# A change to a kernel

A Trainium2 kernel in Tile for eight cores. Each change is traced through the code before it is run; then its result is given, and at the end why.

## The inputs

From the reference program:

~~~python
kernel_name = 'mk_seq_preln_d1_jaxref_r4_102af7'
~~~

The reference program's inputs, by name, type and shape, before any split over the cores:

~~~text
L0_attn_x: bfloat16 [8, 512, 256]
L0_attn_qkv_w: bfloat16 [768, 256]
L0_attn_out_w: bfloat16 [256, 256]
L0_ffn_w1_w: bfloat16 [1024, 256]
L0_ffn_w1_s: bfloat16 [1024]
L0_ffn_w2_w: bfloat16 [1024, 256]
L0_ffn_w2_s: bfloat16 [1024]
L0_ffn_h1_w: bfloat16 [1024, 1024]
L0_ffn_h1_s: bfloat16 [1024]
L0_ffn_h2_w: bfloat16 [1024, 1024]
L0_ffn_h2_s: bfloat16 [1024]
L0_ffn_w3_w: bfloat16 [256, 1024]
L0_ffn_w3_s: bfloat16 [256]
~~~

## The kernel

This version passes the check below. Lines that stand in the diff are not repeated here, as marked.

~~~python
import numpy as np
import concourse.bass as bass
import concourse.tile as tile
# ... lines 4 to 9 stand in the diff
def input_shard_spec():
    return {
        "L0_attn_x": (ALL, None, None),
        "L0_ffn_w1_w": (ALL, None),
        "L0_ffn_w1_s": (ALL,),
        "L0_ffn_w2_w": (ALL, None),
        "L0_ffn_w2_s": (ALL,),
        "L0_ffn_h1_w": (ALL, None),
        "L0_ffn_h1_s": (ALL,),
        "L0_ffn_h2_w": (ALL, None),
        "L0_ffn_h2_s": (ALL,),
        "L0_ffn_w3_w": (None, ALL),
    }
def _constants():
    import ml_dtypes
    ident = np.eye(128, dtype=np.float32)
    perm = np.zeros((128, 256), np.float32)
    for h in range(8):
        for d in range(16):
            perm[16 * h + d, 32 * h + d] = 1.0
        for i in range(8):
            perm[16 * h + 2 * i + 1, 32 * h + 16 + 2 * i] = -1.0
            perm[16 * h + 2 * i, 32 * h + 16 + 2 * i + 1] = 1.0
    p = np.arange(128)
    jm = ((p[:, None] // 32 == p[None, :] // 32) & (p[:, None] % 16 == p[None, :] % 16)).astype(np.float32)
    diag = (p[:, None] <= p[None, :]).astype(np.float32)
    prev = (p[:, None] >= p[None, :]).astype(np.float32)
    prev0 = np.maximum(prev, (p[:, None] < 4).astype(np.float32))
    inv = (1.0 / np.float32(10000.0) ** (np.arange(0, 16, 2, dtype=np.float32) / np.float32(16))).astype(np.float32)
    ang = (np.arange(512, dtype=np.float32)[None, :] * inv[p % 8][:, None]).astype(np.float32)
    trig = np.where((p % 32 < 16)[:, None], np.cos(ang), np.sin(ang)).astype(np.float32)
    t, h = np.arange(4), np.arange(16)
    km = (4 * t[None, :, None] + p[:, None, None] // 32 == h[None, None, :]).astype(np.float32)
    km = np.repeat(km[..., None], 4, 3).reshape(128, 256)
# ... lines 44 to 50 stand in the diff
    out = outs[0]
    x = ins["L0_attn_x"]
    c1, c2 = _constants()
    c1_d = nc.inline_tensor(c1, name="const_first")
    c2_d = nc.inline_tensor(c2, name="const_second")
    groups = [list(range(8))]
    from contextlib import ExitStack
    with ExitStack() as es:
        sb = es.enter_context(tc.sbuf_pool(name="sb", bufs=1))
        wk = es.enter_context(tc.sbuf_pool(name="wk", bufs=2))
        pS = es.enter_context(tc.psum_pool(name="pS", bufs=2))
        pO = es.enter_context(tc.psum_pool(name="pO", bufs=2))
        pG = es.enter_context(tc.psum_pool(name="pG", bufs=2))
        def big(name):
            return pS.tile([128, 2, 512], F32, name=name, tag="s")
        def one(name, shape=(128, 512), dt=F32):
            return pG.tile(list(shape), dt, name=name, tag="g")
        def acc(name, shape=(128, 512), dt=F32):
            return pO.tile(list(shape), dt, name=name, tag="o")
# ... lines 70 to 141 stand in the diff
        hA = sb.tile([128, 8, 512], BF, name="hA")
        hB = sb.tile([128, 8, 512], BF, name="hB")
        hC = sb.tile([128, 8, 512], BF, name="hC")
        ob = sb.tile([128, 4, 256], BF, name="ob")
        send1 = sb.tile([128, 4, 128], BF, name="send1")
        send2 = sb.tile([128, 8, 128], BF, name="send2")
        send3 = sb.tile([128, 10, 128], BF, name="send3")
# ... lines 149 to 236 stand in the diff
            nc.tensor.matmul(ps[:], lhsT=sel, rhs=v1[:, 0, :, :].rearrange("p h d -> p (h d)"), start=True, stop=True)
            nc.vector.tensor_tensor(out=vg[:], in0=ps[:], in1=vmask, op=ALU.mult)
        def globals_p():
            ps = one("pg", (64, 256))
# ... lines 241 to 321 stand in the diff
                ps = big("ph")
                for j in range(2):
                    for kt in range(8):
                        nc.tensor.matmul(ps[:, j, 0:n], lhsT=ev[:, 2 * mp + j, kt, :], rhs=src[:, kt, tok], start=kt == 0, stop=kt == 7)
                nc.scalar.activation(out=dst[:, 2 * mp : 2 * mp + 2, tok], in_=ps[:, :, 0:n], func=ACT.Gelu)
        def last(hf):
            for t in (2 * hf, 2 * hf + 1):
                ps = one("pl", (128, 256))
                for kt in range(8):
# ... lines 331 to 353 stand in the diff
        layer(every3, hB, hC, slice(256, 512))
        last(1)
        allo = sb.tile([128, 8, 1024], BF, name="allo")
        with tc.collective(replica_groups=groups, shared_outs=[allo[:]], sems=1) as cc:
            inc = cc.remote_dma_broadcast_einops(allo[:], ob[:].rearrange("p a b -> p (a b)"), remote_sem=cc.sems[0], repeat="R p f -> S p R f")
            cc.wait_inc(cc.sems[0], inc, acquire=[allo[:]])
        for r in range(8):
            eng = nc.sync if r % 2 else nc.scalar
            eng.dma_start(out=out[r].rearrange("(t p) e -> p t e", p=128), in_=allo[:, r, :].rearrange("p (t e) -> p t e", t=4))
~~~

## The check

Each version is built for the chip and then run in the instruction-level simulator with its race detector on. The run must end, and the outputs must be finite and agree with the reference within bounds. A version can fail by a data race, a semaphore race, a deadlock, NaN or inf, wrong values, a read of memory that it has not written, or a refusal by the build. The simulator fills memory that was never written with NaN and refuses most reads of bytes that still belong to an earlier tile. Tile gives a tile its slot at its first write; tiles of one tag take their slots in the order in which the code first writes them, while other ready work may be reordered; a deadlock over slots is found when the kernel is built.

## Change 1, to the kernel above

~~~diff
--- before.py
+++ after.py
@@ -4,6 +4,8 @@
 from concourse import mybir
 BF = mybir.dt.bfloat16
 F32 = mybir.dt.float32
+I32 = mybir.dt.int32
+E = mybir.EngineType
 ACT = mybir.ActivationFunctionType
 ALU = mybir.AluOpType
 ALL = ("core_a", "core_b", "hbm")
@@ -44,7 +46,8 @@
     vm = np.repeat((p[:, None] // 4 == h[None, :]).astype(np.float32)[..., None], 17, 2).reshape(128, 272)
     sel = (p[:, None] == (np.arange(64) % 4)[None, :]).astype(np.float32)
     first = np.concatenate([ident, perm * 0.25, perm], 1)
-    second = np.concatenate([trig, jm, diag, prev0, diag, prev, diag, prev, diag, km, vm, sel], 1)
+    ones = np.ones((128, 128), np.float32)
+    second = np.concatenate([trig, jm, diag, prev0, diag, prev, diag, prev, diag, km, vm, sel, ones], 1)
     return first.astype(ml_dtypes.bfloat16), second.astype(ml_dtypes.bfloat16)
 def kernel(tc, ins, outs):
     nc = tc.nc
@@ -70,72 +73,59 @@
         k1 = sb.tile([128, 640], BF, name="k1")
         xt = sb.tile([128, 4, 256], BF, name="xt")
         wq = sb.tile([128, 6, 256], BF, name="wq")
-        k2 = sb.tile([128, c2.shape[1]], BF, name="k2")
+        k2 = sb.tile([128, 640], BF, name="k2")
+        k3 = sb.tile([128, c2.shape[1] - 640], BF, name="k3")
         w12 = sb.tile([128, 2, 256], BF, name="w12")
         h1n = sb.tile([128, 1024], BF, name="h1n")
         h2n = sb.tile([128, 1024], BF, name="h2n")
         w3n = sb.tile([128, 2, 128], BF, name="w3n")
-        scl = sb.tile([128, 6], BF, name="scl")
+        scl = sb.tile([128, 4], BF, name="scl")
+        scl3 = sb.tile([128, 2], BF, name="scl3")
         wo = sb.tile([128, 2, 256], BF, name="wo")
         xr = x[0].rearrange("(t p) e -> p t e", p=128)
         wqr = ins["L0_attn_qkv_w"].rearrange("(t p) e -> p t e", p=128)
         nc.sync.dma_start(out=xt[:, 0:2, :], in_=xr[:, 0:2, :])
         nc.scalar.dma_start(out=k1[:], in_=c1_d[:, :])
         nc.sync.dma_start(out=wq[:, 0:4, :], in_=wqr[:, 0:4, :])
-        nc.scalar.dma_start(out=k2[:, 0:640], in_=c2_d[:, 0:640])
+        nc.scalar.dma_start(out=k2[:], in_=c2_d[:, 0:640])
         nc.sync.dma_start(out=xt[:, 2:4, :], in_=xr[:, 2:4, :])
         nc.sync.dma_start(out=wq[:, 4:6, :], in_=wqr[:, 4:6, :])
+        for i, n in enumerate(["w1_s", "w2_s", "h1_s", "h2_s"]):
+            nc.gpsimd.dma_start(out=scl[:, i : i + 1], in_=ins["L0_ffn_" + n].rearrange("(p o) -> p o", o=1))
+        nc.sync.dma_start(out=k3[:], in_=c2_d[:, 640:])
         nc.sync.dma_start(out=w12[:, 0, :], in_=ins["L0_ffn_w1_w"][:, :])
         nc.sync.dma_start(out=w12[:, 1, :], in_=ins["L0_ffn_w2_w"][:, :])
-        nc.gpsimd.dma_start(out=h1n[:], in_=ins["L0_ffn_h1_w"][:, :])
-        for i, n in enumerate(["w1_s", "w2_s", "h1_s", "h2_s"]):
-            nc.gpsimd.dma_start(out=scl[:, i : i + 1], in_=ins["L0_ffn_" + n].rearrange("(p o) -> p o", o=1))
-        nc.sync.dma_start(out=k2[:, 640:], in_=c2_d[:, 640:])
+        nc.sync.dma_start(out=h1n[:], in_=ins["L0_ffn_h1_w"][:, :])
         nc.sync.dma_start(out=h2n[:], in_=ins["L0_ffn_h2_w"][:, :])
         nc.sync.dma_start(out=w3n[:], in_=ins["L0_ffn_w3_w"].rearrange("(t p) e -> p t e", p=128))
-        nc.sync.dma_start(out=scl[:, 4:6], in_=ins["L0_ffn_w3_s"].rearrange("(t p) -> p t", p=128))
+        nc.sync.dma_start(out=scl3[:], in_=ins["L0_ffn_w3_s"].rearrange("(t p) -> p t", p=128))
         nc.sync.dma_start(out=wo[:], in_=ins["L0_attn_out_w"].rearrange("(t p) e -> p t e", p=128))
         ident = k1[:, 0:128]
         perms = [k1[:, 128:384], k1[:, 384:640]]
         trig = k2[:, 0:512]
         jm = k2[:, 512:640]
-        maskA = k2[:, 640 : 640 + 384]
-        maskB = k2[:, 1024:1536]
-        kmask = k2[:, 1536:1792].rearrange("p (t h g) -> p t h g", t=4, h=16)
-        vmask = k2[0:64, 1792:2064]
-        sel = k2[:, 2064:2128]
+        maskA = k3[:, 0:384]
+        maskB = k3[:, 384:896]
+        kmask = k3[:, 896:1152].rearrange("p (t h g) -> p t h g", t=4, h=16)
+        vmask = k3[0:64, 1152:1424]
+        sel = k3[:, 1424:1488]
+        ones = k3[:, 1488:1616]
         halfc = sb.tile([128, 4], F32, name="halfc")
         nc.gpsimd.memset(halfc[:], -0.5)
-        def layernorm(src, dst, n):
-            st = wk.tile([128, n, 6], F32, name="st")
-            mv = wk.tile([128, n, 2], F32, name="mv")
-            rs = wk.tile([128, n], F32, name="rs")
-            for i in range(n):
-                nc.vector.bn_stats(out=st[:, i, :], in_=src(i))
-                nc.vector.bn_aggr(out=mv[:, i, :], in_=st[:, i, :])
-            nc.vector.tensor_scalar(out=rs[:], in0=mv[:, :, 1], scalar1=1e-5, scalar2=None, op0=ALU.add)
-            nc.gpsimd.tensor_tensor(out=rs[:], in0=rs[:], in1=halfc[:, 0:n], op=ALU.pow)
-            for i in range(n):
-                nc.vector.tensor_scalar(
-                    out=dst(i), in0=src(i), scalar1=mv[:, i, 0:1], scalar2=rs[:, i : i + 1],
-                    op0=ALU.subtract, op1=ALU.mult,
-                )
-        def transposes(ps, blocks):
-            for i, b in enumerate(blocks):
-                nc.tensor.transpose(ps[:, i, :], b, ident)
         wqT = sb.tile([128, 2, 2, 512], BF, name="wqT")
         wvT = sb.tile([128, 2, 256], BF, name="wvT")
         woT = sb.tile([128, 2, 256], BF, name="woT")
         xn = sb.tile([128, 4, 256], BF, name="xn")
-        xnT = sb.tile([128, 2, 512], BF, name="xnT")
+        xnT = [sb.tile([128, 2, 256], BF, name=f"xnT{i}") for i in range(2)]
         qT = sb.tile([128, 4, 512], BF, name="qT")
         kR = sb.tile([128, 4, 512], BF, name="kR")
         kT = sb.tile([128, 4, 512], BF, name="kT")
         v1 = sb.tile([128, 4, 16, 17], BF, name="v1")
-        nc.gpsimd.memset(v1[:, :, :, 16:17], 1.0)
         kg = sb.tile([128, 4, 16, 4], BF, name="kg")
         vg = sb.tile([64, 272], BF, name="vg")
         pgs = sb.tile([64, 256], BF, name="pgs")
+        on = sb.tile([128, 4, 256], BF, name="on")
+        rc = sb.tile([128, 4, 16], F32, name="rc")
         x2 = sb.tile([128, 4, 256], F32, name="x2")
         xn2 = sb.tile([128, 4, 256], BF, name="xn2")
         xn2T = sb.tile([128, 2, 512], BF, name="xn2T")
@@ -149,88 +139,122 @@
         every1 = sb.tile([128, 8, 4, 128], BF, name="every1")
         every2 = sb.tile([128, 8, 8, 128], BF, name="every2")
         every3 = sb.tile([128, 8, 10, 128], BF, name="every3")
-        sclf = sb.tile([128, 6], F32, name="sclf")
-        def attn_weights():
-            for qk in range(2):
-                ps = big("pw")
-                for kt in range(2):
-                    for fb in range(2):
-                        nc.tensor.matmul(
-                            ps[:, kt, fb * 256 : fb * 256 + 256], lhsT=wq[:, 2 * qk + fb, kt * 128 : kt * 128 + 128],
-                            rhs=perms[qk], start=True, stop=True,
-                        )
-                for kt in range(2):
-                    if qk == 0:
-                        nc.scalar.copy(out=wqT[:, qk, kt, :], in_=ps[:, kt, :])
-                    else:
-                        nc.vector.tensor_copy(out=wqT[:, qk, kt, :], in_=ps[:, kt, :])
+        sclf = sb.tile([128, 4], F32, name="sclf")
+        sclf3 = sb.tile([128, 2], F32, name="sclf3")
+        def stats(src, n, tag):
+            st = wk.tile([128, n, 6], F32, name="st", tag="st" + tag)
+            mv = wk.tile([128, n, 2], F32, name="mv", tag="mv" + tag)
+            rs = wk.tile([128, n], F32, name="rs", tag="rs" + tag)
+            for i in range(n):
+                nc.vector.bn_stats(out=st[:, i, :], in_=src(i))
+            for i in range(n):
+                nc.vector.bn_aggr(out=mv[:, i, :], in_=st[:, i, :])
+            nc.vector.tensor_scalar(out=rs[:], in0=mv[:, :, 1], scalar1=1e-5, scalar2=None, op0=ALU.add)
+            nc.gpsimd.tensor_tensor(out=rs[:], in0=rs[:], in1=halfc[:, 0:n], op=ALU.pow)
+            return mv, rs
+        def normalize(src, dst, mv, rs, n):
+            for i in range(n):
+                nc.vector.tensor_scalar(
+                    out=dst(i), in0=src(i), scalar1=mv[:, i, 0:1], scalar2=rs[:, i : i + 1],
+                    op0=ALU.subtract, op1=ALU.mult,
+                )
+        def transposes(ps, blocks):
+            for i, b in enumerate(blocks):
+                nc.tensor.transpose(ps[:, i, :], b, ident)
+        def qk_weights(qk):
+            ps = big("pw")
+            for kt in range(2):
+                for fb in range(2):
+                    nc.tensor.matmul(
+                        ps[:, kt, fb * 256 : fb * 256 + 256], lhsT=wq[:, 2 * qk + fb, kt * 128 : kt * 128 + 128],
+                        rhs=perms[qk], start=True, stop=True,
+                    )
+            return ps
+        def v_weights():
             ps = one("pwv", (128, 4, 128), BF)
             transposes(ps, [wq[:, 4 + fb, kt * 128 : kt * 128 + 128] for kt in range(2) for fb in range(2)])
             nc.scalar.copy(out=wvT[:].rearrange("p k (f c) -> p (k f) c", c=128), in_=ps[:])
-        def qkv_in(hf):
+        def x_transpose(hf):
             t0 = 2 * hf
-            tok = slice(256 * hf, 256 * hf + 256)
-            layernorm(lambda i: xt[:, t0 + i, :], lambda i: xn[:, t0 + i, :], 2)
             ps = one("pxT", (128, 4, 128), BF)
             transposes(ps, [xn[:, t0 + t, k * 128 : k * 128 + 128] for k in range(2) for t in range(2)])
-            nc.vector.tensor_copy(out=xnT[:, :, tok], in_=ps[:].rearrange("p (k t) c -> p k (t c)", k=2))
-        def qkv(hf):
+            nc.vector.tensor_copy(out=xnT[hf][:], in_=ps[:].rearrange("p (k t) c -> p k (t c)", k=2))
+        def rope(hf, qk, tp, ps):
+            tok = slice(256 * hf, 256 * hf + 256)
+            dst = kR if qk else qT
+            for j in range(2):
+                for kt in range(2):
+                    c = (2 * tp + j) * 128
+                    nc.tensor.matmul(ps[:, j, :], lhsT=wqT[:, qk, kt, c : c + 128], rhs=xnT[hf][:, kt, :],
+                                     start=kt == 0, stop=kt == 1)
+            nc.vector.tensor_tensor(out=dst[:, 2 * tp : 2 * tp + 2, tok], in0=ps,
+                                    in1=trig[:, tok].unsqueeze(1).to_broadcast([128, 2, 256]), op=ALU.mult)
+        def pair_sum(hf, tp):
+            tok = slice(256 * hf, 256 * hf + 256)
+            ps = one("pk", (128, 2, 256))
+            for j in range(2):
+                nc.tensor.matmul(ps[:, j, :], lhsT=jm, rhs=kR[:, 2 * tp + j, tok], start=True, stop=True)
+            nc.scalar.copy(out=kT[:, 2 * tp : 2 * tp + 2, tok], in_=ps[:])
+        def values(hf):
             t0 = 2 * hf
-            tok = slice(256 * hf, 256 * hf + 256)
-            trb = trig[:, tok].unsqueeze(1).to_broadcast([128, 2, 256])
-            for qk, dst in ((1, kR), (0, qT)):
-                ps = big("pqk")
-                pv = ps[:].rearrange("p a (j c) -> p a j c", j=2)
-                for tp in range(2):
-                    for j in range(2):
-                        for kt in range(2):
-                            c = (2 * tp + j) * 128
-                            nc.tensor.matmul(pv[:, tp, j, :], lhsT=wqT[:, qk, kt, c : c + 128], rhs=xnT[:, kt, tok],
-                                             start=kt == 0, stop=kt == 1)
-                    nc.vector.tensor_tensor(out=dst[:, 2 * tp : 2 * tp + 2, tok], in0=pv[:, tp, :, :], in1=trb, op=ALU.mult)
-            for tp in range(2):
-                ps = one("pk", (128, 2, 256))
-                for j in range(2):
-                    nc.tensor.matmul(ps[:, j, :], lhsT=jm, rhs=kR[:, 2 * tp + j, tok], start=True, stop=True)
-                nc.scalar.copy(out=kT[:, 2 * tp : 2 * tp + 2, tok], in_=ps[:])
             ps = one("pv", (128, 2, 256))
             for t in range(2):
                 for kt in range(2):
-                    nc.tensor.matmul(ps[:, t, :], lhsT=xnT[:, kt, (t0 + t) * 128 : (t0 + t) * 128 + 128], rhs=wvT[:, kt, :],
+                    nc.tensor.matmul(ps[:, t, :], lhsT=xnT[hf][:, kt, t * 128 : t * 128 + 128], rhs=wvT[:, kt, :],
                                      start=kt == 0, stop=kt == 1)
             nc.scalar.copy(out=v1[:, t0 : t0 + 2, :, 0:16], in_=ps[:].rearrange("p t (h d) -> p t h d", d=16))
-        def ffn_weights():
-            nc.vector.tensor_copy(out=sclf[:], in_=scl[:])
-            nc.vector.tensor_scalar(out=sclf[:, 1:2], in0=sclf[:, 1:2], scalar1=0.5, scalar2=None, op0=ALU.mult)
-            for i in range(2):
-                nc.vector.tensor_scalar(out=w12[:, i, :], in0=w12[:, i, :], scalar1=sclf[:, i : i + 1], scalar2=None, op0=ALU.mult)
-            nc.vector.tensor_scalar(out=h1n[:], in0=h1n[:], scalar1=sclf[:, 2:3], scalar2=None, op0=ALU.mult)
-            nc.vector.tensor_scalar(out=h2n[:], in0=h2n[:], scalar1=sclf[:, 3:4], scalar2=None, op0=ALU.mult)
-            for i in range(2):
-                nc.vector.tensor_scalar(out=w3n[:, i, :], in0=w3n[:, i, :], scalar1=sclf[:, 4 + i : 5 + i], scalar2=None, op0=ALU.mult)
-            ps = acc("pw1", (128, 4, 128), BF)
-            transposes(ps, [w12[:, i, k * 128 : k * 128 + 128] for i in range(2) for k in range(2)])
-            nc.scalar.copy(out=send1[:], in_=ps[:])
-            ps = acc("ph1", (128, 8, 128), BF)
-            transposes(ps, [h1n[:, k * 128 : k * 128 + 128] for k in range(8)])
-            nc.vector.tensor_copy(out=send2[:], in_=ps[:])
-            ps = acc("ph2", (128, 8, 128), BF)
-            transposes(ps, [h2n[:, k * 128 : k * 128 + 128] for k in range(8)])
-            nc.scalar.copy(out=send3[:, 0:8, :], in_=ps[:])
-            ps = acc("pw3", (128, 2, 128), BF)
-            transposes(ps, [w3n[:, i, :] for i in range(2)])
-            nc.vector.tensor_copy(out=send3[:, 8:10, :], in_=ps[:])
-            with tc.collective(replica_groups=groups, shared_outs=[every1[:], every2[:], every3[:]], sems=3) as cc:
-                incs = []
-                for i, (e, s) in enumerate([(every1, send1), (every2, send2), (every3, send3)]):
-                    incs.append(cc.remote_dma_broadcast_einops(
-                        e[:].rearrange("p r a b -> p r (a b)"), s[:].rearrange("p a b -> p (a b)"),
-                        remote_sem=cc.sems[i], repeat="R p f -> S p R f"))
-                for i, e in enumerate([every1, every2, every3]):
-                    cc.wait_inc(cc.sems[i], incs[i], acquire=[e[:]])
-            ps = acc("pwo", (128, 4, 128), BF)
-            transposes(ps, [wo[:, fb, kt * 128 : kt * 128 + 128] for kt in range(2) for fb in range(2)])
-            nc.scalar.copy(out=woT[:].rearrange("p k (f c) -> p (k f) c", c=128), in_=ps[:])
+        def shard_blocks(blocks, dst, eng):
+            ps = one("pwt", (128, len(blocks), 128), BF)
+            transposes(ps, blocks)
+            if eng is nc.scalar:
+                nc.scalar.copy(out=dst, in_=ps[:])
+            else:
+                eng.tensor_copy(out=dst, in_=ps[:])
+        def scale(dst, s, eng):
+            eng.tensor_scalar(out=dst, in0=dst, scalar1=s, scalar2=None, op0=ALU.mult)
+        S, P, O = {}, {}, {}
+        def scores(i):
+            hf, pi = divmod(i, 8)
+            hq, pr = divmod(pi, 2)
+            ps = S[i] = big("sc")
+            for a in range(2):
+                r = 2 * pr + a
+                kap = kT[32 * r : 32 * r + 32, hq, :]
+                qap = qT[32 * r : 32 * r + 32, hq, :]
+                s = ps[:, a, :]
+                if hf == 0:
+                    nc.tensor.matmul(s[:, 0:256], lhsT=kap[:, 0:128], rhs=qap[:, 0:256], start=True, stop=True)
+                    nc.tensor.matmul(s[:, 256:384], lhsT=kap[:, 128:256], rhs=qap[:, 128:256], start=True, stop=True)
+                else:
+                    nc.tensor.matmul(s[:, 0:128], lhsT=kap[:, 128:256], rhs=qap[:, 256:384], start=True, stop=True)
+                    nc.tensor.matmul(s[:, 128:384], lhsT=kap[:, 256:384], rhs=qap[:, 256:512], start=True, stop=True)
+                    nc.tensor.matmul(s[:, 384:512], lhsT=kap[:, 384:512], rhs=qap[:, 384:512], start=True, stop=True)
+        def exps(i):
+            n = 384 if i < 8 else 512
+            P[i] = wk.tile([128, 2, 512], BF, name="pT", tag="pT", bufs=5)
+            nc.scalar.activation(out=P[i][:, :, 0:n], in_=S[i][:, :, 0:n], func=ACT.Exp)
+        def mask(i, eng):
+            n = 384 if i < 8 else 512
+            m = maskA if i < 8 else maskB
+            eng.tensor_tensor(out=P[i][:, :, 0:n], in0=P[i][:, :, 0:n],
+                              in1=m.unsqueeze(1).to_broadcast([128, 2, n]), op=ALU.mult)
+        def weighted(i):
+            hf, pi = divmod(i, 8)
+            if pi == 0:
+                O[hf] = [acc(f"o{t}", (128, 16, 17)) for t in range(2)]
+                if hf == 1:
+                    for t in range(2):
+                        nc.tensor.matmul(O[1][t][:].rearrange("p h d -> p (h d)"), lhsT=pgs[:, 128 * t : 128 * t + 128],
+                                         rhs=vg[:], start=True, stop=False, skip_group_check=True)
+            if hf == 0:
+                uses = [(0, 0, 0, True, True), (1, 0, 1, True, False), (1, 1, 2, False, True)]
+            else:
+                uses = [(0, 1, 0, False, False), (0, 2, 1, False, True), (1, 2, 2, False, False), (1, 3, 3, False, True)]
+            for a in range(2):
+                h = 2 * pi + a
+                for t, kc, blk, st, sp in uses:
+                    nc.tensor.matmul(O[hf][t][:, h, :], lhsT=P[i][:, a, blk * 128 : blk * 128 + 128], rhs=v1[:, kc, h, :],
+                                     start=st, stop=sp, skip_group_check=True)
         def globals_kv():
             nc.vector.tensor_tensor(out=kg[:], in0=kT[:, :, 0:4].unsqueeze(2).to_broadcast([128, 4, 16, 4]), in1=kmask, op=ALU.mult)
             ps = one("pvg", (64, 272))
@@ -241,81 +265,57 @@
             for t in range(4):
                 nc.tensor.matmul(ps[:], lhsT=kg[:, t, :, :].rearrange("p h g -> p (h g)"), rhs=qT[:, t, 256:512], start=t == 0, stop=t == 3)
             nc.scalar.activation(out=pgs[:], in_=ps[:], func=ACT.Exp)
-        def attention(hf):
-            nb = 3 if hf == 0 else 4
-            mask = maskA if hf == 0 else maskB
-            o = [acc(f"o{t}", (128, 16, 17)) for t in range(2)]
-            if hf == 1:
-                for t in range(2):
-                    nc.tensor.matmul(o[t][:].rearrange("p h d -> p (h d)"), lhsT=pgs[:, 128 * t : 128 * t + 128],
-                                     rhs=vg[:], start=True, stop=False, skip_group_check=True)
-            for hq in range(4):
-                for pr in range(2):
-                    ps = big("sc")
-                    for a in range(2):
-                        r = 2 * pr + a
-                        rows = slice(32 * r, 32 * r + 32)
-                        kap = kT[rows, hq, :]
-                        qap = qT[rows, hq, :]
-                        s = ps[:, a, :]
-                        if hf == 0:
-                            nc.tensor.matmul(s[:, 0:256], lhsT=kap[:, 0:128], rhs=qap[:, 0:256], start=True, stop=True)
-                            nc.tensor.matmul(s[:, 256:384], lhsT=kap[:, 128:256], rhs=qap[:, 128:256], start=True, stop=True)
-                        else:
-                            nc.tensor.matmul(s[:, 0:128], lhsT=kap[:, 128:256], rhs=qap[:, 256:384], start=True, stop=True)
-                            nc.tensor.matmul(s[:, 128:384], lhsT=kap[:, 256:384], rhs=qap[:, 256:512], start=True, stop=True)
-                            nc.tensor.matmul(s[:, 384:512], lhsT=kap[:, 384:512], rhs=qap[:, 384:512], start=True, stop=True)
-                    pt = wk.tile([128, 2, 512], BF, name="pT", tag="pT", bufs=4)
-                    nc.scalar.activation(out=pt[:, :, 0 : nb * 128], in_=ps[:, :, 0 : nb * 128], func=ACT.Exp)
-                    eng = nc.vector if (2 * hq + pr) % 4 != 2 else nc.gpsimd
-                    eng.tensor_tensor(out=pt[:, :, 0 : nb * 128], in0=pt[:, :, 0 : nb * 128],
-                                      in1=mask.unsqueeze(1).to_broadcast([128, 2, nb * 128]), op=ALU.mult)
-                    if hf == 0:
-                        uses = [(0, 0, 0, True, True), (1, 0, 1, True, False), (1, 1, 2, False, True)]
-                    else:
-                        uses = [(0, 1, 0, False, False), (0, 2, 1, False, True), (1, 2, 2, False, False), (1, 3, 3, False, True)]
-                    for a in range(2):
-                        h = 4 * hq + 2 * pr + a
-                        for t, kc, blk, st, sp in uses:
-                            nc.tensor.matmul(o[t][:, h, :], lhsT=pt[:, a, blk * 128 : blk * 128 + 128], rhs=v1[:, kc, h, :],
-                                             start=st, stop=sp, skip_group_check=True)
-            on = wk.tile([128, 2, 256], BF, name="on")
-            rc = wk.tile([128, 2, 16], F32, name="rc")
+        def divide(hf):
             for t in range(2):
-                nc.vector.reciprocal(out=rc[:, t, :], in_=o[t][:, :, 16])
+                g = 2 * hf + t
+                nc.vector.reciprocal(out=rc[:, g, :], in_=O[hf][t][:, :, 16])
                 nc.vector.tensor_tensor(
-                    out=on[:, t, :].rearrange("p (h d) -> p h d", d=16), in0=o[t][:, :, 0:16],
-                    in1=rc[:, t, :].unsqueeze(2).to_broadcast([128, 16, 16]), op=ALU.mult)
-            return on
-        def post(hf, on):
+                    out=on[:, g, :].rearrange("p (h d) -> p h d", d=16), in0=O[hf][t][:, :, 0:16],
+                    in1=rc[:, g, :].unsqueeze(2).to_broadcast([128, 16, 16]), op=ALU.mult)
+        oT = [sb.tile([128, 2, 2, 128], BF, name=f"oT{i}") for i in range(2)]
+        LN2 = {}
+        def post_a(hf):
+            ps = one("poT", (128, 4, 128), BF)
+            transposes(ps, [on[:, 2 * hf + t, k * 128 : k * 128 + 128] for t in range(2) for k in range(2)])
+            nc.vector.tensor_copy(out=oT[hf][:].rearrange("p t k c -> p (t k) c"), in_=ps[:])
+        def post_b(hf):
             t0 = 2 * hf
-            oT = wk.tile([128, 2, 2, 128], BF, name="oT")
-            ps = one("poT", (128, 4, 128), BF)
-            transposes(ps, [on[:, t, k * 128 : k * 128 + 128] for t in range(2) for k in range(2)])
-            nc.vector.tensor_copy(out=oT[:].rearrange("p t k c -> p (t k) c"), in_=ps[:])
             ps = one("py", (128, 2, 256))
             for t in range(2):
                 for k in range(2):
-                    nc.tensor.matmul(ps[:, t, :], lhsT=oT[:, t, k, :], rhs=woT[:, k, :], start=k == 0, stop=k == 1)
+                    nc.tensor.matmul(ps[:, t, :], lhsT=oT[hf][:, t, k, :], rhs=woT[:, k, :], start=k == 0, stop=k == 1)
             nc.vector.tensor_tensor(out=x2[:, t0 : t0 + 2, :], in0=ps[:], in1=xt[:, t0 : t0 + 2, :], op=ALU.add)
-            layernorm(lambda i: x2[:, t0 + i, :], lambda i: xn2[:, t0 + i, :], 2)
+            LN2[hf] = stats(lambda i: x2[:, t0 + i, :], 2, "p")
+        def post_c(hf):
+            t0 = 2 * hf
+            normalize(lambda i: x2[:, t0 + i, :], lambda i: xn2[:, t0 + i, :], *LN2[hf], 2)
+        def post_d(hf):
+            t0 = 2 * hf
             ps = one("px2", (128, 4, 128), BF)
             transposes(ps, [xn2[:, t0 + t, k * 128 : k * 128 + 128] for k in range(2) for t in range(2)])
             nc.scalar.copy(out=xn2T[:, :, 256 * hf : 256 * hf + 256], in_=ps[:].rearrange("p (k t) c -> p k (t c)", k=2))
-        def stage1(hf, alloc):
+        ZG = {}
+        def gate_mm(hf, mp, alloc):
             tok = slice(256 * hf, 256 * hf + 256)
-            for mp in range(4):
-                z, g = alloc("z"), alloc("gg")
-                for dst, which in ((z, 0), (g, 1)):
-                    for j in range(2):
-                        for kt in range(2):
-                            nc.tensor.matmul(dst[:, j, :], lhsT=every1[:, 2 * mp + j, 2 * which + kt, :], rhs=xn2T[:, kt, tok],
-                                             start=kt == 0, stop=kt == 1)
-                th = wk.tile([128, 2, 256], BF, name="th")
-                u = wk.tile([128, 2, 256], F32, name="u")
-                nc.scalar.activation(out=th[:], in_=z, func=ACT.Tanh, scale=0.5)
-                nc.vector.scalar_tensor_tensor(out=u[:], in0=th[:], scalar=1.0, in1=z, op0=ALU.add, op1=ALU.mult)
-                nc.vector.tensor_tensor(out=hA[:, 2 * mp : 2 * mp + 2, tok], in0=u[:], in1=g, op=ALU.mult)
+            z, g = ZG[hf, mp] = alloc()
+            for dst, which in ((z, 0), (g, 1)):
+                for j in range(2):
+                    for kt in range(2):
+                        nc.tensor.matmul(dst[:, j, :], lhsT=every1[:, 2 * mp + j, 2 * which + kt, :], rhs=xn2T[:, kt, tok],
+                                         start=kt == 0, stop=kt == 1)
+        def gate(hf, mp):
+            tok = slice(256 * hf, 256 * hf + 256)
+            z, g = ZG[hf, mp]
+            th = wk.tile([128, 2, 256], BF, name="th")
+            u = wk.tile([128, 2, 256], F32, name="u")
+            nc.scalar.activation(out=th[:], in_=z, func=ACT.Tanh, scale=0.5)
+            nc.vector.scalar_tensor_tensor(out=u[:], in0=th[:], scalar=1.0, in1=z, op0=ALU.add, op1=ALU.mult)
+            nc.vector.tensor_tensor(out=hA[:, 2 * mp : 2 * mp + 2, tok], in0=u[:], in1=g, op=ALU.mult)
+        def small_zg():
+            return [one(n, (128, 2, 256))[:] for n in ("z", "gg")]
+        def big_zg():
+            t = big("zg")
+            return [t[:, i, :].rearrange("p (a b) -> p a b", a=2) for i in range(2)]
         def layer(ev, src, dst, tok):
             n = tok.stop - tok.start
             for mp in range(4):
@@ -331,23 +331,163 @@
                     nc.tensor.matmul(ps[:], lhsT=hC[:, kt, 128 * t : 128 * t + 128],
                                      rhs=every3[:, kt, 8:10, :].rearrange("p a b -> p (a b)"), start=kt == 0, stop=kt == 7)
                 nc.vector.tensor_tensor(out=ob[:, t, :], in0=ps[:], in1=x2[:, t, :], op=ALU.add)
-        qkv_in(0)
-        attn_weights()
-        qkv(0)
-        qkv_in(1)
-        qkv(1)
-        globals_kv()
-        ffn_weights()
-        on = attention(0)
-        globals_p()
-        post(0, on)
-        stage1(0, lambda n: one(n, (128, 2, 256))[:])
-        on = attention(1)
-        post(1, on)
-        def from_big(n):
-            t = big(n)
-            return t[:, 0, :].rearrange("p (a b) -> p a b", a=2)
-        stage1(1, from_big)
+        def check_sums():
+            cnt = sb.tile([128, 1], I32, name="cnt")
+            le = wk.tile([128, 64], F32, name="le")
+            ok = wk.tile([128, 64], BF, name="ok")
+            r = rc[:].rearrange("p t h -> p (t h)")
+            nc.vector.tensor_scalar(out=le[:], in0=r, scalar1=1e24, scalar2=None, op0=ALU.is_le)
+            nc.vector.scalar_tensor_tensor(out=ok[:], in0=r, scalar=1e-24, in1=le[:], op0=ALU.is_ge, op1=ALU.mult)
+            ps = one("pc", (128, 64))
+            nc.tensor.matmul(ps[:], lhsT=ones, rhs=ok[:], start=True, stop=True)
+            with nc.allow_low_precision("counts up to 8192"):
+                nc.vector.tensor_reduce(out=cnt[:], in_=ps[:], op=ALU.add, axis=mybir.AxisListType.X)
+            return nc.values_load(cnt[0:1, 0:1], min_val=0, max_val=8192)
+        def redo():
+            with tc.For_i(0, 4, 1) as i:
+                kS = wk.tile([128, 512], BF, name="kS", bufs=1)
+                qS = wk.tile([128, 512], BF, name="qS", bufs=1)
+                vS = wk.tile([128, 4, 68], BF, name="vS", bufs=1)
+                oS = wk.tile([128, 4, 64], BF, name="oS", bufs=1)
+                nc.vector.tensor_copy(out=kS[:].unsqueeze(1), in_=kT[:, bass.ds(i, 1), :])
+                nc.vector.tensor_copy(out=qS[:].unsqueeze(1), in_=qT[:, bass.ds(i, 1), :])
+                nc.vector.tensor_copy(out=vS[:], in_=v1[:].rearrange("p t h d -> p t (h d)")[:, :, bass.ds(i * 68, 68)])
+                for r in range(4):
+                    rows = slice(32 * r, 32 * r + 32)
+                    for t in range(4):
+                        n = 128 * (t + 1)
+                        sp = big("sq")
+                        nc.tensor.matmul(sp[:, 0, 0:n], lhsT=qS[rows, 128 * t : 128 * t + 128], rhs=kS[rows, 0:n], start=True, stop=True)
+                        sm = wk.tile([128, 512], F32, name="sm")
+                        nc.vector.tensor_copy(out=sm[:, 0:n], in_=sp[:, 0, 0:n])
+                        nc.gpsimd.affine_select(out=sm[:, 0:n], in_=sm[:, 0:n], compare_op=ALU.is_ge, fill=-1e30,
+                                                base=128 * t, channel_multiplier=1, pattern=[[-1, n]])
+                        if t:
+                            nc.gpsimd.affine_select(out=sm[:, 4:n], in_=sm[:, 4:n], compare_op=ALU.is_ge, fill=-1e30,
+                                                    base=4 - 128 * t + 128, channel_multiplier=-1, pattern=[[1, n - 4]])
+                        mx = wk.tile([128, 1], F32, name="mx")
+                        nc.vector.tensor_reduce(out=mx[:], in_=sm[:, 0:n], op=ALU.max, axis=mybir.AxisListType.X)
+                        nc.vector.tensor_scalar(out=mx[:], in0=mx[:], scalar1=-1.0, scalar2=None, op0=ALU.mult)
+                        pb = wk.tile([128, 512], BF, name="pb")
+                        nc.scalar.activation(out=pb[:, 0:n], in_=sm[:, 0:n], func=ACT.Exp, bias=mx[:], scale=1.0)
+                        tp = one("pbT", (128, 4, 128), BF)
+                        transposes(tp, [pb[:, 128 * c : 128 * c + 128] for c in range(t + 1)])
+                        pq = wk.tile([128, 4, 128], BF, name="pq")
+                        nc.vector.tensor_copy(out=pq[:, 0 : t + 1, :], in_=tp[:, 0 : t + 1, :])
+                        op = acc("op", (128, 17))
+                        for c in range(t + 1):
+                            nc.tensor.matmul(op[:], lhsT=pq[:, c, :], rhs=vS[:, c, 17 * r : 17 * r + 17], start=c == 0, stop=c == t)
+                        iv = wk.tile([128, 1], F32, name="iv")
+                        nc.vector.reciprocal(out=iv[:], in_=op[:, 16:17])
+                        nc.vector.tensor_scalar(out=oS[:, t, 16 * r : 16 * r + 16], in0=op[:, 0:16], scalar1=iv[:], scalar2=None, op0=ALU.mult)
+                nc.vector.tensor_copy(out=on[:, :, bass.ds(i * 64, 64)], in_=oS[:])
+            for hf in range(2):
+                post_a(hf)
+                post_b(hf)
+                post_c(hf)
+                post_d(hf)
+            for mp in range(4):
+                gate_mm(0, mp, small_zg)
+                gate(0, mp)
+        order = es.enter_context(tc.manual_schedule(engines={E.PE, E.Activation, E.DVE, E.Pool}))
+        ln = stats(lambda i: xt[:, i, :], 2, "a")
+        nc.gpsimd.memset(v1[:, :, :, 16:17], 1.0)
+        pk = qk_weights(1)
+        nc.scalar.copy(out=wqT[:, 1, 0, :], in_=pk[:, 0, :])
+        nc.scalar.copy(out=wqT[:, 1, 1, :], in_=pk[:, 1, :])
+        ln_b = stats(lambda i: xt[:, 2 + i, :], 2, "b")
+        normalize(lambda i: xt[:, i, :], lambda i: xn[:, i, :], *ln, 2)
+        x_transpose(0)
+        pq_ = qk_weights(0)
+        nc.scalar.copy(out=wqT[:, 0, 0, :], in_=pq_[:, 0, :])
+        nc.vector.tensor_copy(out=wqT[:, 0, 1, :], in_=pq_[:, 1, :])
+        kb, qb = big("pqk"), big("pqk")
+        kb = kb[:].rearrange("p a (j c) -> p a j c", j=2)
+        qb = qb[:].rearrange("p a (j c) -> p a j c", j=2)
+        rope(0, 1, 0, kb[:, 0])
+        rope(0, 0, 0, qb[:, 0])
+        pair_sum(0, 0)
+        rope(0, 1, 1, kb[:, 1])
+        rope(0, 0, 1, qb[:, 1])
+        v_weights()
+        pair_sum(0, 1)
+        normalize(lambda i: xt[:, 2 + i, :], lambda i: xn[:, 2 + i, :], *ln_b, 2)
+        values(0)
+        def prep_scales():
+            nc.vector.tensor_copy(out=sclf[:], in_=scl[:])
+            nc.vector.tensor_scalar(out=sclf[:, 1:2], in0=sclf[:, 1:2], scalar1=0.5, scalar2=None, op0=ALU.mult)
+            nc.vector.tensor_copy(out=sclf3[:], in_=scl3[:])
+            for i in range(2):
+                scale(w12[:, i, :], sclf[:, i : i + 1], nc.vector)
+        def send_12():
+            shard_blocks([w12[:, i, k * 128 : k * 128 + 128] for i in range(2) for k in range(2)], send1[:], nc.scalar)
+        def pool_scales():
+            scale(h1n[:], sclf[:, 2:3], nc.gpsimd)
+            for i in range(2):
+                scale(w3n[:, i, :], sclf3[:, i : i + 1], nc.gpsimd)
+            scale(h2n[:], sclf[:, 3:4], nc.gpsimd)
+        def gate_all(hf, mp, alloc):
+            gate_mm(hf, mp, alloc)
+            gate(hf, mp)
+        def open_sends():
+            with tc.collective(replica_groups=groups, shared_outs=[every1[:], every2[:], every3[:]], sems=3) as cc:
+                incs = []
+                for i, (e, s) in enumerate([(every1, send1), (every2, send2), (every3, send3)]):
+                    incs.append(cc.remote_dma_broadcast_einops(
+                        e[:].rearrange("p r a b -> p r (a b)"), s[:].rearrange("p a b -> p (a b)"),
+                        remote_sem=cc.sems[i], repeat="R p f -> S p R f"))
+                for i, e in enumerate([every1, every2, every3]):
+                    cc.wait_inc(cc.sems[i], incs[i], acquire=[e[:]])
+        fill = {
+            0: [prep_scales, lambda: x_transpose(1)],
+            1: [lambda: rope(1, 1, 0, one("pr", (128, 2, 256))[:]), pool_scales],
+            2: [lambda: rope(1, 0, 0, one("pr", (128, 2, 256))[:]), lambda: pair_sum(1, 0)],
+            3: [lambda: rope(1, 1, 1, one("pr", (128, 2, 256))[:]), send_12],
+            4: [lambda: rope(1, 0, 1, one("pr", (128, 2, 256))[:]), lambda: pair_sum(1, 1)],
+            5: [lambda: values(1), globals_kv],
+            6: [lambda: shard_blocks([h1n[:, k * 128 : k * 128 + 128] for k in range(8)], send2[:], nc.vector), globals_p],
+            7: [lambda: shard_blocks([h2n[:, k * 128 : k * 128 + 128] for k in range(8)], send3[:, 0:8, :], nc.scalar)],
+            8: [lambda: shard_blocks([w3n[:, i, :] for i in range(2)], send3[:, 8:10, :], nc.vector), open_sends,
+                lambda: shard_blocks([wo[:, fb, kt * 128 : kt * 128 + 128] for kt in range(2) for fb in range(2)],
+                                     woT[:].rearrange("p k (f c) -> p (k f) c", c=128), nc.scalar)],
+            9: [lambda: post_a(0)],
+            10: [lambda: post_b(0)],
+            11: [lambda: post_c(0), lambda: post_d(0)],
+            13: [lambda: gate_all(0, 0, small_zg)],
+            15: [lambda: gate_all(0, 1, small_zg)],
+        }
+        on_pool = {10, 13}
+        scores(0)
+        exps(0)
+        scores(1)
+        exps(1)
+        for i in range(16):
+            if i + 2 < 16:
+                scores(i + 2)
+            mask(i, nc.gpsimd if i in on_pool else nc.vector)
+            if i + 2 < 16:
+                exps(i + 2)
+            if i == 8:
+                divide(0)
+            for f in fill.get(i, []):
+                f()
+            if i >= 1:
+                weighted(i - 1)
+        weighted(15)
+        divide(1)
+        post_a(1)
+        gate_mm(0, 2, small_zg)
+        post_b(1)
+        gate(0, 2)
+        safe = check_sums()
+        post_c(1)
+        gate_mm(0, 3, small_zg)
+        post_d(1)
+        gate(0, 3)
+        with tc.If(safe != 8192):
+            redo()
+        for mp in range(4):
+            gate_all(1, mp, big_zg)
         layer(every2, hA, hB, slice(0, 512))
         layer(every3, hB, hC, slice(0, 256))
         last(0)
~~~

### Trace

1. The diff, in order.
 - Header: adds `I32` and `E`. `_constants` appends 128 columns of ones to `second`.
 - Loads: `k2` splits into `k2` (640 columns) and `k3`; `scl` splits into `scl` (4) and `scl3` (2). `h1n` moves from the gpsimd queue to sync.
 - `layernorm` becomes `stats` and `normalize`. `xnT` becomes two tiles; `on`, `rc` and `oT` become `sb` tiles.
 - qkv, attention, post and stage1 become small functions using tags `s`, `g`, `o` and `pT` (bufs 4 to 5). `ffn_weights` transposes move from tag `o` to tag `g`.
 - New `check_sums`, `redo`, `tc.If` and `tc.For_i`.
 - The call order is rewritten under `tc.manual_schedule(engines={E.PE, E.Activation, E.DVE, E.Pool})`, with `fill` lists.

2. Constant offsets. Widths of `second` are 512+128+7·128+256+272+64+128 = 2256, so `k3` has 1616 columns. Old offsets minus 640 are 0, 384, 896, 1152 and 1424, and `ones` is 1488:1616. All match, and each tile has its own DMA.

3. PSUM space. `pS` holds 2 tiles of [128,2,512] fp32, so 4 banks. `pO` and `pG` hold 2 one-bank tiles each. The total is 8 banks, the whole of PSUM as the Trainium skill gives it. Tag `g` therefore has exactly two slots.

4. Do the opening `s` tiles block each other? `pk` takes one slot and `pq_` the other. `kb` needs `pk` freed; its two `nc.scalar.copy` calls stand earlier. `qb` needs `pq_` freed; its scalar and vector copies stand earlier. Between `kb` and `qb`, the tag-`g` tile of `pair_sum(0, 0)` has its reader, a scalar copy, right after its matmuls. Then `scores(0)` needs `kb` freed, and the last rope reads precede it. Nothing waits on later code.

5. The loop, trips 0, 7 and 15. `scores(2)` needs the slot of `S[0]`, read by `exps(0)`, issued earlier. At trip 7 `scores(9)` needs `S[7]`, and `exps(7)` was issued in trip 5. Trip 15 issues no scores. For `pT`, `exps(i+2)` takes the sixth tile once `weighted(i-3)` has finished; trip i-2 issued that. Fill tiles on tag `g` are written and consumed inside one function, and `gate_all` runs `gate_mm` then `gate` before another `g` tile. These close.

6. Are all heads of `O[0]` written when `divide(0)` reads them? The line is `if i == 8: divide(0)`, and the same trip ends with `weighted(i - 1)`. Through trip 7 the calls made are `weighted(0)` to `weighted(6)`. With `h = 2 * pi + a`, heads 0 to 13 are written. `weighted(7)`, heads 14 and 15, comes after `divide(0)` in trip 8. `reciprocal(... in_=O[hf][t][:, :, 16])` covers all 16 heads. No other writer exists, and tag `o` has no earlier tile, because the weight transposes left it. So the division reads PSUM columns 238 to 271 unwritten. The later `weighted(7)` merely waits as a write after a read. This is a real fault, met once the simulator runs. `redo` could rewrite `on` afterwards, since NaN comparisons would lower the count, but the bad read has already happened.

7. The tail, on tag `g`:
 - `post_a(1)`: `poT`, consumed at once by `tensor_copy`.
 - `gate_mm(0, 2, small_zg)`: `z` and `gg` both come from `one`, tag `g`. Both slots are now held.
 - `post_b(1)`: `ps = one("py", ...)`, a third tile of that tag.
 - `gate(0, 2)`: the only readers of `z` and `gg`, an ACT tanh and two DVE ops.

 Can `py` get a slot? It needs `z` or `gg` released. The last reader of `z` is the DVE `scalar_tensor_tensor` in `gate(0, 2)`. The last reader of `gg` is the DVE `tensor_tensor` after it.

8. Can those DVE ops run before `post_b(1)`? `post_b` issues on DVE `tensor_tensor(out=x2..., in0=ps[:] ...)` and then `bn_stats`, all ahead of `gate(0, 2)` in code. `E.DVE` and `E.PE` are in the `manual_schedule` set, whose evident purpose is to keep the written order on those engines. Then the x2 add waits for the `py` matmuls, the `py` matmuls wait for the slot of `z`, the slot waits for the DVE read in `gate(0, 2)`, and that read stands behind the x2 add on the DVE. The Trainium skill states that the VectorE queue is strict FIFO, so nothing overtakes there. The cycle is closed. ACT can run the tanh, but that alone does not free `z`.

9. Does the second interleave repeat it? `gate_mm(0, 3, small_zg)` takes both slots, then `post_d(1)` asks for `px2` before `gate(0, 3)`. PE must write `px2` and ACT must copy it before the tanh of `gate(0, 3)`; the tanh waits behind that copy. The same cycle occurs, through ACT. `check_sums` uses `pc` on tag `g` after `gate(0, 2)` is issued, so that one closes.

10. Remaining places. `h1n` and `w3n` are scaled on Pool with both operands in SBUF, which is legal. `affine_select` works on the SBUF tile `sm`. `mask` on Pool touches SBUF only. `redo` slices with `bass.ds` stay in range: i*68 reaches 204+68 = 272, and i*64 reaches 256. In `redo`, `gate_mm` and `gate` alternate without a third `g` tile. No operand fault shows there.

11. Weighing. The slot cycle of steps 7 to 8 depends on no timing, given that the named engines keep the written order, and a deadlock over slots is found at build, before any simulated read. The unwritten read of step 6 would come later, in the simulator. It would be what shows if the manual schedule let the ops of `gate(0, 2)` and `gate(0, 3)` move ahead. The forecast is a deadlock reported at build.

Verdict before the run: it deadlocks (chance of passing: 3 in 100).

### Result

The version deadlocked.

~~~text
concourse.bass_interp.DeadlockException: Deadlock detected!
Tile py_713 (needed by I-714, InstMatmult from kernel.py::286) is waiting for a slot of tag 'g' of pool 'pG' (bufs=2); all of that tag's slots are held by gg_704, z_703.
If the tiles on a line above must be live at the same time, raise bufs= for their tag or give some of them another tag.
Core 0, ins I-715, InstMatmult from kernel.py::286 deadlocked waiting for instruction I-714, InstMatmult from kernel.py::286 to start in instruction I-715
Core 0, ins I-716, InstMatmult from kernel.py::286 deadlocked waiting for instruction I-715, InstMatmult from kernel.py::286 to start in instruction I-716
Core 0, ins I-718, InstTensorTensor from kernel.py::287 deadlocked waiting for instruction I-715, InstMatmult from kernel.py::286 to complete in instruction I-718
Core 0, ins I-718, InstTensorTensor from kernel.py::287 deadlocked waiting for instruction I-717, InstMatmult from kernel.py::286 to complete in instruction I-718
Core 0, ins I-722, InstBNStats from kernel.py::149 deadlocked waiting for instruction I-718, InstTensorTensor from kernel.py::287 to complete in instruction I-722
Core 0, ins I-723, InstBNStats from kernel.py::149 deadlocked waiting for instruction I-718, InstTensorTensor from kernel.py::287 to complete in instruction I-723
Core 0, ins I-723, InstBNStats from kernel.py::149 deadlocked waiting for instruction I-722, InstBNStats from kernel.py::149 to start in instruction I-723
Core 0, ins I-724, InstBNStatsAggregate from kernel.py::151 deadlocked waiting for instruction I-722, InstBNStats from /opt
~~~

## Trying a fix

Steps 7 and 8 found it: `py_713` wants tag `g` while `gg_704` and `z_703` hold both slots. Each pair needs its `gate` before the next `g` tile. Step 9's `px2` cycle and step 6's early `divide(0)` need reordering too.

~~~diff
--- before.py
+++ after.py
@@ -468,21 +468,21 @@
             if i + 2 < 16:
                 exps(i + 2)
-            if i == 8:
-                divide(0)
             for f in fill.get(i, []):
                 f()
             if i >= 1:
                 weighted(i - 1)
+            if i == 8:
+                divide(0)
         weighted(15)
         divide(1)
         post_a(1)
         gate_mm(0, 2, small_zg)
+        gate(0, 2)
         post_b(1)
-        gate(0, 2)
         safe = check_sums()
         post_c(1)
         gate_mm(0, 3, small_zg)
+        gate(0, 3)
         post_d(1)
-        gate(0, 3)
         with tc.If(safe != 8192):
             redo()
~~~

Both gate pairs are now read before `py` and `px2` ask for tag `g`. `divide(0)` follows `weighted(7)`, so all 16 heads are written, and it still precedes `post_a(0)` and the reuse of tag `o` in `weighted(8)`. No space total changes. The remaining risk is a fault hidden so far in `check_sums`, in `redo` under the manual schedule, or in the sends. The orders recounted close, so a pass is more likely than not. Chance of passing: 77 in 100.

The patched version passed the check.

The run confirms that the three reorderings together pass the check; the patched version was not run on a chip, and no hunk was tested alone. The patch cures the slot cycle. It gives up the written overlap in which `post_b(1)` and `post_d(1)` stood between a pair's matmuls and its gate. Giving `gate_mm(0, 2, ...)` and `gate_mm(0, 3, ...)` the allocator `big_zg`, which draws on tag `s`, is another place to mend by the printed lines.

## Why change 1 failed

A slot of a tag comes free only after the last access to its tile, here its last read. With `bufs=2` on `pG`, a live `z` and `gg` leave tag `g` none, so their reads must not stand behind work that waits for a third tile. That `tc.manual_schedule(...)` keeps the written order is inferred from its name and fits the message. Before the change, `stage1` filled and read each pair in one trip.

A read of PSUM also has to stand after every write that it needs. `attention` once divided after its whole loop.

On a chip. The build stops while the instructions are being ordered, so no program exists and nothing reaches a chip.

The trace in hindsight. Steps 7 and 8 decided it.

Step 4 is false in one point. It puts the `pair_sum(0, 0)` tile "Between `kb` and `qb`". First writes come from `rope(0, 1, 0, kb[:, 0])` and then `rope(0, 0, 0, qb[:, 0])`; `pair_sum(0, 0)` follows both. Its conclusion stands.

Step 8 rests partly on a guess, the "evident purpose" of `manual_schedule`; the result agrees with it.

Step 6's second fault holds on the printed lines, but no run showed it: the build stopped first, and the patched version already has `divide(0)` after `weighted(7)`. Step 9's second cycle was likewise not shown by a run of its own, and the patched version lacks it too.

To carry over. When a hand-ordered schedule splits a producer from its consumer, count the tiles of each tag that are live in between against `bufs`, and check whether the reads that free a slot stand behind work that waits for one. Check too that each read stands after the last write it needs.
